# A change to a kernel

A Trainium2 kernel in raw Bass. Each change is traced through the code before it is run; then its result is given, and at the end why.

## The inputs

The reference program's inputs, by name, type and shape:

~~~text
x: float32 [8, 256, 512]
ctx_2048: float32 [8, 256, 512]
mask_Bx1x2048_bf1: bool [8, 1, 512]
mask_1x1xSxS2_fc1: float32 [1, 1, 256, 256]
mask_Bx1xSxS2_ff1: float32 [8, 1, 256, 256]
L0_xattn_Wq: float32 [256, 256]
L0_xattn_bq: float32 [256]
L0_xattn_Wk: float32 [256, 256]
L0_xattn_bk: float32 [256]
L0_xattn_Wv: float32 [256, 256]
L0_xattn_bv: float32 [256]
L1_xattn_ln1_s: float32 [512]
L1_xattn_ln1_b: float32 [512]
L1_xattn_w_qkv: float32 [512, 1536]
L1_xattn_b_qkv: float32 [1536]
L1_xattn_w_ao: float32 [512, 512]
L1_xattn_b_ao: float32 [512]
L1_xattn_ln2_s: float32 [512]
L1_xattn_ln2_b: float32 [512]
L1_xattn_w_q: float32 [512, 512]
L1_xattn_b_q: float32 [512]
L1_xattn_w_kv: float32 [512, 1024]
L1_xattn_b_kv: float32 [1024]
L1_xattn_w_co: float32 [512, 512]
L1_xattn_b_co: float32 [512]
L1_xattn_ln3_s: float32 [512]
L1_xattn_ln3_b: float32 [512]
L1_xattn_w1: float32 [512, 2048]
L1_xattn_b1: float32 [2048]
L1_xattn_w2: float32 [2048, 512]
L1_xattn_b2: float32 [512]
~~~

## The kernel

This version passes the check below. Parts that the changes do not touch are left out, as marked.

~~~python
from contextlib import ExitStack
import numpy as np
import concourse.bass as bass
from concourse import mybir
F32 = mybir.dt.float32
F32R = mybir.dt.float32r
U8 = mybir.dt.uint8
I32 = mybir.dt.int32
ALU = mybir.AluOpType
ACT = mybir.ActivationFunctionType
AX = mybir.AxisListType.X
P = 128
NB = 8
S = 256
D = 512
NH = 16
SB = S // P
DC = D // P
HG = 4
NG = NH // HG
# ... lines 21 to 31 left out
ONE_AT, FAR_AT, FAR_OFF = range(3)
# ... lines 33 to 35 left out
    def __init__(self, sem, per, before=0):
        self.sem, self.per, self.before = sem, per, before
# ... lines 38 to 47 left out
def inverse_root_step(eng, links, part, var, y, u):
# ... lines 49 to 51 left out
    if part == 0:
        linked(eng.tensor_scalar(y.bitcast(I32), var.bitcast(I32), 1, None, ALU.logical_shift_right))
        linked(eng.tensor_scalar(y.bitcast(I32), y.bitcast(I32), -1, ROOT_GUESS, ALU.mult, ALU.add))
    else:
        linked(eng.tensor_tensor(u, y, y, ALU.mult))
        linked(eng.scalar_tensor_tensor(out=u, in0=u, scalar=-0.5, in1=var, op0=ALU.mult, op1=ALU.mult))
        linked(eng.scalar_tensor_tensor(out=var if part == 3 else y, in0=u, scalar=1.5, in1=y, op0=ALU.add, op1=ALU.mult))
def layer0(nc, d, g):
    GROUPS = NB * NG
    PAIRS = GROUPS // 2
    LAG = 13
    RING, PROBS, OUTS = 4, 4, 3
    FINISH = 5
    X, ident, row, moments, ps = g["X"], g["ident"], g["row"], g["moments"], g["ps"]
    z, x_mean, x_var, six, two = g["z0"], g["x_mean"], g["x_var"], g["six"], g["two"]
    SC, ST, VB, MB = 0, 4, 6, 7
    LAST = NB - 1
    def turn_step(w):
        return 1 if w < GROUPS else 2
    def items_at(w, s):
        if s in (3, 6) and w % 2 == 0 and w // 2 + 1 < PAIRS:
            return [("q" if s == 3 else "k", w // 2 + 1, (0, 1))]
        if s == turn_step(w) and 0 <= w - 1 < GROUPS:
            return [("turn", w - 1, (0, 1))]
        if s == 6 and w % 4 == 3 and w + 1 < GROUPS:
            return [("v", (w + 1) // 2, (0, 1))]
        if s == 6 and w % 4 == 1 and w < GROUPS:
            return [("v", w // 4 * 2 + 1, (0, 1))]
        if s == 5 and w == 0:
            return [("v", 0, (0, 1))]
        return []
    head = [("k", 0), ("q", 0)]
    items = head + [x[:2] for w in range(GROUPS + 3) for s in range(8) for x in items_at(w, s) if 0 in x[2]]
    number = {x: n for n, x in enumerate(items)}
    with ExitStack() as ctx:
        def sb(name, shape, dt=F32):
            return ctx.enter_context(nc.sbuf_tensor(name, shape, dt))
        def sem(name):
            return g["whole"].enter_context(nc.semaphore("l0_" + name))
        std_a = sb("std_a", [P, SB, D])
        mean_a = sb("mean_a", [P, SB, D])
# ... lines 93 to 108 stand in the diff
        second[0] = sb("second0", [P, SB, D])
        shares_of = sb("shares_of", [P, 2, 2, D], F32R)
        scrap = sb("scrap", [P, D])
        b0 = sb("b0", [P, 2, SB])
        bv0 = sb("bv0", [P, S])
        ident_r = sb("ident_r", [P, P], F32R)
        nmax = sb("nmax", [P, 2, DC, HG])
        wide = sb("wide", [P, DC, P], F32R)
        top = sb("top", [P, 2, D], F32R)
        v = sb("v", [P, DC, NH, 4 * HD0])
        prob = sb("prob", [P, PROBS, 2, D])
# ... lines 120 to 125 stand in the diff
        wide_tops = wide[:, :, 0:2 * HG].rearrange("p j (h e) -> p j h e", e=2)
        s_set = sem("set")
        s_wk, s_wq, s_wv = sem("wk"), sem("wq"), sem("wv")
        s_ident = sem("ident")
        s_first_bits = sem("first_bits")
        s_first_c, s_first_x = sem("first_c"), sem("first_x")
        s_head = {x: sem(f"head_{x[0]}") for x in head}
        s_big = sem("big")
        s_wself = [sem(f"wself{k}") for k in range(3)]
        s_wh, s_wl = sem("w_hi"), sem("w_lo")
        s_xh, s_xl = sem("x_hi"), sem("x_lo")
        s_ch, s_cl = sem("c_hi"), sem("c_lo")
        s_load = [sem(f"load{k}") for k in range(2)]
        s_bits = sem("bits")
        s_zero = sem("zero")
        s_const = sem("const")
        s_one = sem("one")
        s_far_out = sem("far_out")
        s_first_out = {name: sem("first_out_" + name) for name in "qk"}
        s_first_in = [sem(f"first_in{p}") for p in range(2)]
        s_out = {name: sem("rows_" + name) for name in "qk"}
        s_top = [sem(f"top{p}") for p in range(2)]
        s_ring = {name: [sem(f"ring_{name}{k}") for k in range(RING)] for name in "qk"}
        s_score = sem("score")
        s_max = sem("max")
        s_hi = sem("hi")
        s_wide = sem("wide")
        s_st = sem("st")
        s_exp = sem("exp")
        s_pv = sem("pv")
        s_item = sem("item")
# ... lines 157 to 167 left out
        s_mask = sem("mask")
        s_far = sem("far")
        s_masked = sem("masked")
# ... lines 171 to 200 left out
        def regrouped(n, k):
            times, by_pool = (n - k + OUTS) // OUTS, 2 * (GROUPS - 2) // OUTS
# ... lines 203 to 210 left out
        g["gates"] = {
# ... lines 212 to 215 left out
            "turn before last": [(s_free, freed("turn", GROUPS - 2))],
            "last turn": [(s_free, freed("turn", GROUPS - 1))],
            "maxima": [(s_max, 8 * GROUPS)],
            "turned but one": [(s_st, 8 * (GROUPS - 1))],
            "turned scores": [(s_st, 8 * GROUPS)],
            "values out": [(s_vout, 2 * GROUPS)],
            "regroups": [x for k in range(OUTS) for x in regrouped(2 * GROUPS - 1, k)],
            "moments": [(s_fin, FINISH * LAST + 3)],
            "finished": [(s_fin, FINISH * NB)],
        }
    def regroup(eng, n):
        b, G, p = n // (2 * NG), n // 2 % NG, n % 2
        eng.wait_ge(s_vout, n + 1)
        if G == 0 and p == 0 and b >= 2:
            eng.wait_ge(s_fin, FINISH * (b - 2) + 3)
        done = (s_re if n < 2 * (GROUPS - 2) else s_last_re)[n % OUTS]
        for k in range(2):
            head = HG * G + 2 * p + k
            at = HD0 * (head % (NH // 2))
            base = 2 * QD * k
            eng.dma_start(d["sums0"][b % 2, head:head + 1, :], v_out[base + 2 * HD0:base + 2 * HD0 + 1, n % OUTS, :])\
               .then_inc(done, DMA)
            for j, dst in enumerate((mean_in, second)):
                eng.dma_start(dst[b % 2][at:at + HD0, G // 2, :], v_out[base + HD0 * j:base + HD0 * (j + 1), n % OUTS, :])\
                   .then_inc(done, DMA)
    def sync(eng, lead):
        def load(b):
            eng.dma_start(c_in[:, b % 2, :, :], d["ctx"][b].rearrange("(h p) t -> p h t", p=P)).then_inc(s_load[b % 2], DMA)
            eng.dma_start(X[:, b, :, :], d["x"][b].rearrange("(h p) t -> p h t", p=P)).then_inc(s_load[b % 2], DMA)
# ... lines 245 to 249 left out
        def far_out(b):
# ... lines 251 to 257 left out
            constants_out(1, far, s_far_out, 0, RING if b else 1)
        def rows_out(name, m, slots=(0, 1)):
            k, at = "qk".index(name), slice(2 * m % RING + slots[0], 2 * m % RING + slots[-1] + 1)
# ... lines 261 to 269 left out
            for part, row in ((0, 0), (0, 48), (1, 16)) if name == "q" else ((0, 0), (0, 16), (1, 48)):
                eng.dma_start(d["rows0"][k, at].rearrange("s p (i r) t -> (s p i) r t", r=ROWS)[:, row:row + HD0, :],
# ... lines 272 to 278 left out
        def first_rows_in(name, p):
            k = "qk".index(name)
# ... lines 281 to 283 left out
        def rows_in(name, n):
            k = "qk".index(name)
# ... lines 286 to 298 left out
        bits = d["mask0"].rearrange("b o t -> o b t").broadcast_to([P, NB, D])
        eng.dma_start(c_in[:, 0, :, :], d["ctx"][0].rearrange("(h p) t -> p h t", p=P)).then_inc(s_first_c, DMA)
        eng.dma_start(w0[:, :, S:2 * S], d["w0"][:, :, S:2 * S]).then_inc(s_wk, DMA)
        eng.dma_start(X[:, 0, :, :], d["x"][0].rearrange("(h p) t -> p h t", p=P)).then_inc(s_first_x, DMA)
# ... lines 303 to 314 left out
        constants_out(1, far, s_far_out, 1, 2)
# ... lines 316 to 320 left out
        constants_out(1, far, s_far_out, 2, RING)
        eng.dma_start(m_in[:, 1:, :], bits[:, 1:, :]).then_inc(s_bits, DMA)
# ... lines 323 to 340 left out
        for w in range(GROUPS + 3):
# ... lines 342 to 344 left out
            if 0 <= w - 1 < GROUPS:
                tops_in(w - 1)
            if w % NG == 3 and b >= 0 and w < GROUPS:
                shares_back(b)
            if GROUPS <= w < GROUPS + 2:
                regroup(eng, 2 * (w - 2))
            lead(w, False)
            if GROUPS <= w < GROUPS + 2:
                regroup(eng, 2 * (w - 2) + 1)
# ... lines 354 to 364 left out
            if w == GROUPS + 2:
# ... lines 366 to 371 left out
            if w == GROUPS - 2:
# ... lines 373 to 377 left out
    def tensor(eng, lead):
        def item(name, n, parts=(0, 1)):
# ... lines 380 to 390 left out
            if name in "qk":
                col = slice(P * half, P * (half + 1))
                if b == 0:
                    if half == 0 and 0 in parts:
                        eng.wait_ge(s_first_x if name == "q" else s_first_c, DMA)
                    for c in parts:
                        src = X[:, 0, c, :] if name == "q" else c_in[:, 0, c, :]
                        mm = eng.matmul(bank, (wq if name == "q" else wk)[:, c, col], src,
                                        start=(c == 0), stop=(c == SB - 1))
                else:
                    k = "qk".index(name)
# ... lines 402 to 451 left out
        def put_off(w, s):
            return w < GROUPS and 0 < s < 7 and any(x[0] != "turn" for x in items_at(w, s))
# ... lines 454 to 461 left out
        for w in range(GROUPS + 2):
            for s in range(8):
                N = 8 * w + s
                M = N - LAG
                if w < GROUPS:
# ... lines 467 to 475 left out
                if 0 <= M < 8 * GROUPS:
# ... lines 477 to 482 left out
                for m in reversed(kept if not put_off(w, s) else []):
                    if 0 <= m < 8 * GROUPS:
# ... lines 485 to 489 left out
    def vector(eng, lead):
# ... lines 491 to 497 left out
        def low_x(b, c):
            eng.wait_ge(s_xh, b)
            eng.tensor_tensor(x_lo[:, c, :], X[:, b, c, :], x_hi[:, c, :].bitcast(F32), ALU.subtract).then_inc(s_xl, 1)
# ... lines 501 to 504 left out
        def rest_of(name, m):
            k = "qk".index(name)
            eng.wait_ge(s_high[name], m + 1)
            eng.scalar_tensor_tensor(out=shares_of[:, k, 1, :], in0=bank_of(name, m), scalar=b0[:, k, m % 2:m % 2 + 1],
                                     in1=shares_of[:, k, 0, :].bitcast(F32), op0=ALU.add, op1=ALU.subtract)\
               .then_inc(evicted(name, m), 1)
        def maxima(N):
            n, j, p, at = N // 8, N % 4, N % 8 // 4, SC + 2 * (N % 2)
            eng.wait_ge(s_score, N + 1)
            eng.tensor_reduce(nmax[:, n % 2, j, 2 * p:2 * p + 2], ps[:, at:at + 2, :], AX, ALU.max,
                              negate=True).then_inc(s_max, 1)
        def spread_maxima(n):
            eng.wait_ge(s_max, 8 * n + 8)
            if n:
                made(eng, "turn", n - 1)
            else:
                eng.wait_ge(s_zero, 1)
            eng.tensor_copy(wide_tops[:, :, :, 0], nmax[:, n % 2, :, :]).then_inc(s_hi, 1)
            eng.wait_ge(s_hi, n + 1)
            eng.tensor_tensor(wide_tops[:, :, :, 1], nmax[:, n % 2, :, :],
                              wide_tops[:, :, :, 0].bitcast(F32), ALU.subtract).then_inc(s_wide, 1)
        def values(n):
            b, hf = n // 2, n % 2
            made(eng, "v", n)
            if b:
                eng.wait_ge(s_pv, 8 * (NG * (b - 1) + 2 * hf + 2))
            half = slice(NH // 2 * hf, NH // 2 * (hf + 1))
            eng.tensor_tensor(v[:, :, half, 0:HD0],
                              ps[:, MB, :].rearrange("p (c h e) -> p c h e", c=DC, e=HD0),
                              bv0[:, P * hf:P * (hf + 1)].rearrange("p (h e) -> p h e", e=HD0)[:, None, :, :]
                              .broadcast_to([P, DC, NH // 2, HD0]), ALU.add).then_inc(s_free, 1)
# ... lines 536 to 543 stand in the diff
            if b == 0 and h == 0:
                eng.wait_ge(s_const, 6 * DMA)
            eng.tensor_tensor_reduce(scrap[:], X[:, b, h, :], X[:, b, h, :], 1.0, 0.0,
                                     ALU.mult, ALU.add, sums[:, b, 1, h:h + 1]).then_inc(links.sem, 1)
            eng.wait_ge(links.sem, links.after())
        def moments_of_x(b):
            eng.reciprocal(cnt[:, b, 1:2], cnt[:, b, 0:1]).then_inc(links.sem, 1)
            eng.wait_ge(links.sem, links.after())
            eng.tensor_scalar(x_mean[:, b, :], sums[:, b, 0, :], cnt[:, b, 1:2], None, ALU.mult).then_inc(links.sem, 1)
            eng.wait_ge(links.sem, links.after())
            eng.tensor_scalar(x_var[:, b, :], sums[:, b, 1, :], cnt[:, b, 1:2], None, ALU.mult).then_inc(links.sem, 1)
            eng.wait_ge(links.sem, links.after())
            eng.tensor_tensor(sums[:, b, 2, :], x_mean[:, b, :], x_mean[:, b, :], ALU.mult).then_inc(links.sem, 1)
            eng.wait_ge(links.sem, links.after())
            eng.tensor_tensor(x_var[:, b, :], x_var[:, b, :], sums[:, b, 2, :], ALU.subtract).then_inc(links.sem, 1)
            eng.wait_ge(links.sem, links.after())
            eng.tensor_scalar(x_var[:, b, :], x_var[:, b, :], 0.0, EPS, ALU.max, ALU.add).then_inc(s_stat, 1)
        def shares(b):
            eng.wait_ge(s_z, DMA * (b + 1))
            eng.reciprocal(z[:], z[:]).then_inc(s_rz, 1)
        def positive_variance(b):
            eng.wait_ge(s_fin, FINISH * b + 3)
            eng.tensor_scalar(std_a[:], std_a[:], 0.0, None, ALU.max).then_inc(s_relu, 1)
        def normal_x(b):
            eng.wait_ge(s_root, b + 1)
            eng.reciprocal(x_var[:, b, :], x_var[:, b, :]).then_inc(links.sem, 1)
            eng.wait_ge(links.sem, links.after())
            for h in range(SB):
                ins = eng.tensor_scalar(X[:, b, h, :], X[:, b, h, :], x_mean[:, b, h:h + 1], x_var[:, b, h:h + 1],
                                        ALU.subtract, ALU.mult)
# ... lines 574 to 580 stand in the diff
            eng.bn_aggr(two[:], six[:]).then_inc(links.sem, 1)
            eng.wait_ge(links.sem, links.after())
            eng.tensor_scalar(moments[:, b, h, :], two[:], 1.0, None, ALU.mult)
        eng.memset(v[:, :, :, 2 * HD0:4 * HD0], 1.0).then_inc(s_ones, 1)
        eng.wait_ge(s_set, 2 * DMA)
        rest_of("k", 0)
        rest_of("q", 0)
        eng.wait_ge(s_ident, DMA)
        eng.tensor_copy(ident_r[:], ident[:])
        for w in range(GROUPS + 2):
            for s in range(8):
                if w < GROUPS:
                    maxima(8 * w + s)
                if w % 2 == 0 and s in (4, 7) and w // 2 + 1 < PAIRS:
                    rest_of("q" if s == 4 else "k", w // 2 + 1)
                if w == 1 and s in (2, 3):
                    low_weights(s - 2)
                if w % NG == 1 and w // NG + 1 < NB and s in (4, 5):
                    low_x(w // NG + 1, s - 4)
                if w % NG == 1 and w // NG + 1 < NB and s in (6, 7):
                    low_context(w // NG + 1, s - 6)
                if s == 7 and w % 2:
                    for x in items_at(w, 6):
                        values(x[1])
                if (w, s) == (0, 6):
                    values(0)
                if s == 7:
                    if w < GROUPS:
                        spread_maxima(w)
                b = w // NG
                if w % NG == 3 and b < NB:
                    if s in (2, 4):
                        masked_x(b, s // 2 - 1)
                if w % NG == 0 and 0 <= b - 1 < NB:
                    if s in (0, 1):
                        squares_of_x(b - 1, s)
                    if s == 3:
# ... lines 618 to 629 stand in the diff
        def late(run, m):
            if (run, m) == (0, 2):
                shares(LAST)
            if (run, m) == (0, 6):
                all_regrouped(eng, 2 * GROUPS - 1)
                eng.wait_ge(s_rw, NB * SB * DMA)
                late_product(mean_a[:], mean_in[1][:], rz[:], ALU.mult)
            if (run, m) == (0, 7):
                late_product(second[1][:], second[1][:], rz[:], ALU.mult)
            if (run, m) == (0, 9):
                eng.wait_ge(s_msq, NB)
                eng.wait_ge(s_fin, FINISH * LAST + 2)
                late_product(std_a[:], second[1][:], std_a[:], ALU.subtract)
            if (run, m) == (0, 10):
                positive_variance(LAST)
            if (run, m) == (3, 12):
                normal_x(LAST)
            if (run, m) == (4, 9):
                eng.wait_ge(s_xn, NB)
                late_product(X[:, LAST, :, :], X[:, LAST, :, :], std_a[:], ALU.mult)
            if (run, m) == (4, 10):
                eng.wait_ge(s_fin, FINISH * LAST + 4)
                late_product(X[:, LAST, :, :], X[:, LAST, :, :], mean_a[:], ALU.add)
            if run == 4 and m in (11, 12):
                last_mask(LAST, m - 11)
        return late
    def scalar(eng, lead):
        def exponentials(M):
            eng.wait_ge(s_st, M + 1)
            if M >= PROBS:
                eng.wait_ge(s_pv, M - PROBS + 1)
            eng.activation(prob[:, M % PROBS, :, :], ps[:, ST:ST + 2, :], ACT.Exp,
# ... lines 662 to 674 stand in the diff
            made(eng, name, m)
            if m:
                written(eng, name, m - 1)
            eng.activation(shares_of[:, k, 0, :], bank_of(name, m), ACT.Identity, bias=b0[:, k, m % 2:m % 2 + 1])\
               .then_inc(s_high[name], 1)
        def take_turn(n):
            made(eng, "turn", n)
            if n >= 2:
                for p in range(2):
                    eng.wait_ge(s_top[p], 2 * DMA * (n - 1))
            eng.activation(top[0:2 * HG, n % 2, :], ps[0:2 * HG, MB, :], ACT.Copy).then_inc(s_free, 1)
        def take_values(n):
            eng.wait_ge(s_pv, 4 * n + 4)
            if n >= OUTS:
                for done, value in regrouped(n - OUTS, n % OUTS):
                    eng.wait_ge(done, value)
            eng.activation(v_out[:, n % OUTS, :], ps[:, VB, :], ACT.Copy).then_inc(s_vout, 1)
        def high_x(b):
            arrived(eng, b)
            made(eng, "q", 2 * b - 1)
            eng.activation(x_hi[:], X[:, b, :, :], ACT.Copy).then_inc(s_xh, 1)
        def high_context(b):
            made(eng, "k", 2 * b - 1)
            eng.activation(c_hi[:], c_in[:, b % 2, :, :], ACT.Copy).then_inc(s_ch, 1)
        def high_weights(k):
            eng.activation(w_terms[k][0], w0[:, :, S * k:S * (k + 1)], ACT.Copy).then_inc(s_wh, 1)
        def mean_squared(b):
            eng.wait_ge(s_fin, FINISH * b + 1)
            eng.activation(std_a[:], mean_a[:], ACT.Square).then_inc(s_msq, 1)
        def roots(b):
# ... lines 705 to 708 left out
        eng.dma_start(row[:], d["row"]).then_inc(s_set, DMA)
        eng.dma_start(b0[:], d["b0"]).then_inc(s_set, DMA)
        eng.dma_start(ident[:], d["ident"]).then_inc(s_ident, DMA)
        eng.dma_start(m_in[:, 0:1, :], d["mask0"].rearrange("b o t -> o b t").broadcast_to([P, NB, D])[:, 0:1, :])\
           .then_inc(s_first_bits, DMA)
        eng.wait_ge(s_set, 2 * DMA)
        eng.activation(loaded[:], b0[:, 0, 0:1], ACT.Identity)
        eng.wait_ge(s_zero, 1)
        eng.activation(scrap[:], wide[:].rearrange("p j c -> p (j c)").bitcast(F32), ACT.Identity,
                       bias=row[:, ONE_AT:ONE_AT + 1]).then_inc(s_one, 1)
        masks(0)
        high_of("k", 0)
        high_of("q", 0)
        taken(eng, "q", 0)
        for part, at in ((0, 0), (0, 48), (1, 16)):
            eng.dma_start(d["rows0"][0, 0:1].rearrange("s p (i r) t -> (s p i) r t", r=ROWS)[:, at:at + HD0, :],
                          shares_of[0:ROWS, 0, part, :].bitcast(F32)).then_inc(s_first_out["q"], DMA)
        for w in range(GROUPS + 2):
            b = w // NG
            for s in range(8):
                M = 8 * w + s - LAG
                if w % 2 == 0 and s in (4, 7) and w // 2 + 1 < PAIRS:
                    high_of("q" if s == 4 else "k", w // 2 + 1)
                if 0 <= M < 8 * GROUPS:
                    exponentials(M)
                if s == 0 and w % NG == 2 and b + 1 < NB:
                    masks(b + 1)
                if s in (1, 5) and 0 <= w - 2 < GROUPS:
                    take_values(2 * (w - 2) + s // 4)
                if s == turn_step(w) and 0 <= w - 1 < GROUPS:
                    take_turn(w - 1)
                if w == 1 and s in (0, 1):
                    high_weights(s)
                if w % NG == 1 and b + 1 < NB:
                    if s == 2:
# ... lines 744 to 752 stand in the diff
            if (run, m) == (0, 8):
                mean_squared(LAST)
            if (run, m) == (3, 9):
                roots(LAST)
        return late
    def gpsimd(eng):
        def squares(n):
            taken(eng, "v", n)
            half = slice(NH // 2 * (n % 2), NH // 2 * (n % 2 + 1))
            vv = v[:, :, half, 0:HD0]
            eng.tensor_tensor(v[:, :, half, HD0:2 * HD0], vv, vv, ALU.mult).then_inc(s_sq, 1)
        def by_halves(out, a, b, op):
            for h in range(SB):
                ins = eng.tensor_tensor(out[:, h, :], a[:, h, :], b[:, h, :], op)
            ins.then_inc(s_fin, 1)
        def finish_shares(b, k):
            if k == 0:
                all_regrouped(eng, 2 * NG * b + 2 * NG - 1)
                eng.wait_ge(s_rw, (b + 1) * SB * DMA)
                by_halves(mean_a, mean_in[b % 2], rz, ALU.mult)
            else:
                by_halves(second[b % 2], second[b % 2], rz, ALU.mult)
        def finish_variance(b):
            eng.wait_ge(s_msq, b + 1)
            eng.wait_ge(s_fin, FINISH * b + 2)
            by_halves(std_a, second[b % 2], std_a, ALU.subtract)
        def finish_x(b, k):
            rows = X[:, b, :, :]
            if k == 0:
                eng.wait_ge(s_xn, b + 1)
                by_halves(rows, rows, std_a, ALU.mult)
            else:
                eng.wait_ge(s_fin, FINISH * b + 4)
                by_halves(rows, rows, mean_a, ALU.add)
        eng.memset(wide[:].bitcast(F32), 0.0).then_inc(s_zero, 1)
        eng.wait_ge(s_ones, 1)
        squares(0)
        for w in range(GROUPS):
# ... lines 791 to 812 stand in the diff
def attention(nc, d, g):
    STEPS, UNITS, RUNS = 16, 8, 2 * NB
    X, ident, moments, rstd, ps = g["X"], g["ident"], g["moments"], g["rstd"], g["ps"]
    SC, PT, OB, IB, TB = 0, 2, 4, 7, 6
    SCALE = float(HD1) ** -0.5
    AHEAD = [("q", 0), ("k", 0), ("q", 1), ("k", 1), ("v", 0), ("v", 1)]
    ROLES = ("q", "k", "v", "out")
    TERMS = ((0, 0), (0, 1), (1, 0))
    UNREAD = {(3, 11): 9}
    def item_at(run, m):
        if m == 1 and 0 < run < RUNS:
            return ("k", 1, run)
        if m in (3, 5) and run:
            return ("out", m // 5, run - 1)
        at = {7: ("q", 0), 9: ("k", 0), 11: ("v", 0), 13: ("v", 1), 15: ("q", 1)}
        if m in at and run + 1 < RUNS:
            return at[m] + (run + 1,)
        return None
    G0 = NB * NG
    LOTS = [(None, (0, 0, 5)), (3, (0, 5, 7)), (5, (0, 7, 8), (1, 0, 4)), (9, (1, 4, 8)), (13, (2, 0, 5)),
            (None, (2, 5, 8))]
    FIRST = {2: ((2, 0),), 3: ((2, 1),), 4: ((2, 2),), 5: ((2, 3),), 13: ((3, 0),), 14: ((3, 1),), 15: ((3, 2), (3, 3))}
    CROSS = {1: ((2, 0), (2, 1)), 2: ((2, 2), (2, 3)), 3: ((0, 0), (0, 1)), 5: ((0, 2), (0, 3)),
             6: ((1, 0), (1, 1)), 7: ((1, 2), (1, 3))}
    PLACE = ((0, 1, 2, 3), (1, 2, 0, 3))
    LATER = {9: ((3, 0),), 10: ((3, 1),), 11: ((3, 2),), 12: ((3, 3),)}
    def pieces_at(run, m):
        of = {0: FIRST, NB - 1: CROSS, NB: LATER}.get(run, {})
        return [(1 if run else 0, role, c) for role, c in of.get(m, ())]
    items = [x + (0,) for x in AHEAD] + [item_at(run, m) for run in range(RUNS + 1) for m in range(STEPS)
                                         if (run < RUNS or m in (3, 5)) and item_at(run, m)]
    number = {x: n for n, x in enumerate(items)}
    with ExitStack() as ctx:
        def sb(name, shape, dt=F32):
            return ctx.enter_context(nc.sbuf_tensor("at_" + name, shape, dt))
# ... lines 848 to 1006 left out
    def tensor(eng):
# ... lines 1008 to 1040 left out
        def item(name, n, run, parts=(0, 1)):
# ... lines 1042 to 1045 left out
            role, layer = ROLES.index(name), run // NB
# ... lines 1047 to 1109 left out
        def lead(w, s, after):
            step = 8 * (w - G0) + s
            if not after:
                if step == 2:
                    taken(eng, "q", 0, 0)
                return
            if step in (-4, -2):
                turn_x(0, (step + 4) // 2)
            if step == 0:
                gate(eng, "q weights")
            if step == 3:
                gate(eng, "last turn")
                gate(eng, "k weights")
            if step == 9:
                gate(eng, "v weights")
            ahead = [0, 1, 3, 4, 5, 6, 7, 8, 9, 10, 11, 12]
            if step in ahead:
                n, part = divmod(ahead.index(step), 2)
# ... lines 1128 to 1132 left out
        def runs(then):
# ... lines 1134 to 1137 left out
            for run in range(RUNS):
                for m in range(STEPS):
# ... lines 1140 to 1155 left out
                    for part, step in enumerate((m + 1, m)):
                        if step % 2 and item_at(run, step):
                            item(*item_at(run, step), (part,))
# ... lines 1159 to 1172 left out
    def vector(eng):
        links = Links(s_link)
        links.start(0)
        def mask_off(n):
            eng.tensor_scalar(off[:], masks[n % 2][:], 1.0, -OFF, ALU.subtract, ALU.mult).then_inc(s_off, 1)
# ... lines 1178 to 1180 left out
        def maxima(run, m):
            i, j, at = m % 2, m // 2 % 2, STEPS * run + m
            eng.wait_ge(s_score, at + 1)
            eng.scalar_tensor_tensor(out=t[:, i, :, :], in0=ps[:, SC + i, :].rearrange("p (h k) -> p h k", h=2), scalar=-SCALE,
                                     in1=masks[mask_of(run)][:, j, :][:, None, :].broadcast_to([P, 2, S]),
                                     op0=ALU.mult, op1=ALU.mult).then_inc(s_t, 1)
            eng.wait_ge(s_t, at + 1)
            for k in range(2):
                ins = eng.tensor_tensor_reduce(t[:, i, k, :], t[:, i, k, :], off[:, j, :], 1.0, NEVER,
                                               ALU.add, ALU.min, nmax[:, m % 4, k:k + 1])
            ins.then_inc(s_max, 1)
        def variances(n):
            for layer, first, last in LOTS[n][1:]:
                eng.tensor_scalar(rstd[:, layer, first:last, :], moments[:, first:last, :, 1], EPS, None, ALU.add)\
                   .then_inc(links.sem, 1)
                eng.wait_ge(links.sem, links.after())
            inverse_roots(n, 0)
        def inverse_roots(n, part):
            lot = LOTS[n][1:]
            at = slice(SB * (NB * lot[0][0] + lot[0][1]), SB * (NB * lot[-1][0] + lot[-1][2]))
            size = at.stop - at.start
            inverse_root_step(eng, links, part, rstd[:].rearrange("p n b s -> p (n b s)")[:, at], guess[:, 0, 0:size],
                              guess[:, 1, 0:size])
        def layer_norm(run):
            b = run % NB
            for s in range(SB):
                eng.tensor_scalar(xn[:, s, :], X[:, b, s, :], moments[:, b, s, 0:1],
                                  rstd[:, run // NB, b, s:s + 1], ALU.subtract, ALU.mult).then_inc(s_xn, 1)
# ... lines 1209 to 1212 left out
        def residual(run, s):
            made(eng, "out", s, run)
            rows = X[:, run % NB, s, :]
            eng.tensor_tensor(rows, out_bank(run, s), rows, ALU.add).then_inc(s_free, 1)
# ... lines 1217 to 1219 left out
            eng.tensor_tensor(rows, rows, b_rows[run // NB][:, 0, :], ALU.add).then_inc(s_part, 1)
        def statistics(run, s):
            eng.wait_ge(s_part, 2 * run + s + 1)
            eng.bn_stats(six[:], X[:, run % NB, s, :]).then_inc(links.sem, 1)
            eng.wait_ge(links.sem, links.after())
            eng.bn_aggr(moments[:, run % NB, s, :], six[:]).then_inc(links.sem, 1)
            eng.wait_ge(links.sem, links.after())
        def low_x(run, n):
            eng.wait_ge(s_x, 2 * run + n + 1)
            half = slice(2 * n, 2 * n + 2)
            eng.tensor_tensor(x_lo[:, half, :], xn[:, :, S * n:S * (n + 1)], x_hi[:, half, :].bitcast(F32),
                              ALU.subtract).then_inc(s_xlo, 1)
        def low_context(run, n):
            eng.wait_ge(s_chi, 2 * (run - NB) + n + 1)
            half = slice(2 * n, 2 * n + 2)
            eng.tensor_tensor(c_lo[:, half, :], raw_context(run - NB)[:, half, :], c_hi[:, half, :].bitcast(F32),
                              ALU.subtract).then_inc(s_clo, 1)
        def normal(run, G):
            eng.wait_ge(s_taken, NG * run + G + 1)
            eng.wait_ge(s_pv, UNITS * run + 2 * G + 2)
            if NG * run + G >= 2:
                eng.wait_ge(s_hlo, NG * run + G - 1)
            eng.tensor_tensor(h_raw[:, G % 2, :], ps[:, OB + G % 2, 0:S], rz_wide[:], ALU.mult).then_inc(s_norm, 1)
        def low_heads(run, G):
            eng.wait_ge(s_hhi, NG * run + G + 1)
            eng.scalar_tensor_tensor(out=h_lo[:, G, :], in0=h_raw[:, G % 2, :],
                                     scalar=g["b_feat"][:, 4 + run // NB, G:G + 1], in1=h_hi[:, G, :].bitcast(F32),
                                     op0=ALU.add, op1=ALU.subtract).then_inc(s_hlo, 1)
        def low_weights(layer, role, c):
            if layer == 0 and c == 0 and role < 3:
                made(eng, ROLES[role], 1, 0)
            eng.wait_ge(s_whi, 4 * (4 * layer + PLACE[layer][role]) + c + 1)
            eng.tensor_tensor(weights(1, role)[:, c, :], weights(2, role)[:, c, :],
# ... lines 1253 to 1262 stand in the diff
                high_parts(0, "q", 0)
            if step == 3:
                gate(eng, "loads")
                mask_off(0)
            if step == 5:
                high_parts(0, "k", 0)
            if step == 8:
                high_parts(0, "q", 1)
            if step == 9:
                eng.wait_ge(s_turned, 2)
                layer_norm(1)
            if step == 10:
                high_parts(0, "k", 1)
            for n in {11: (0,), 12: (1, 2), 13: (3,)}.get(step, ()):
                for c in range(2):
                    low_weights(0, n // 2, 2 * (n % 2) + c)
        def runs(late, then):
            maxima(0, 0)
            maxima(0, 1)
            for run in range(RUNS):
                for m in range(STEPS):
                    u, T = m // 2, m // 4
                    if m == 2 and run:
                        low_heads(run - 1, 3)
                    if m + 2 < STEPS:
                        maxima(run, m + 2)
                    elif run + 1 < RUNS:
                        if m + 2 == STEPS and run + 1 >= NB:
                            eng.wait_ge(s_max, STEPS * (run + 1))
                            b = run + 1 - NB
# ... lines 1293 to 1329 left out
                    for n, of in enumerate(LOTS):
                        if (run, m) == (of[0], 9):
                            variances(n)
                        if run == of[0] and m in (10, 11, 12):
                            inverse_roots(n, m - 9)
# ... lines 1335 to 1352 left out
        def roots():
            last = len(LOTS) - 1
            variances(last)
            for part in range(1, 4):
                inverse_roots(last, part)
        return lead, runs, roots
    def scalar(eng):
        def probabilities(run, m):
            T, j, p = m // 4, m // 2 % 2, m % 2
            eng.wait_ge(s_max, STEPS * run + m + 1)
            for i in range(2):
                ins = eng.activation(prob[:, m % 2, i, :], t[:, p, i, :], ACT.Exp, scale=-1.0,
                                     bias=nmax[:, m % 4, i:i + 1],
                                     accum_out=z[:, T % 2, j, 2 * p + i:2 * p + i + 1])
            ins.then_inc(s_exp, 1)
        def take(name, n, run):
# ... lines 1369 to 1374 left out
            for T in range(2):
                ins = eng.activation(low[:, k, T, :].bitcast(F32), ps[:, IB, S * T:S * (T + 1)], ACT.Identity,
                                     bias=g["b_feat"][:, 2 * layer + k, 2 * n + T:2 * n + T + 1])
            ins.then_inc(s_free, 1)
        def take_x(run, n):
            eng.wait_ge(s_turned, 2 * run + n + 1)
            gb = g["gb"][:, run // NB, :, :]
            for c in range(2 * n, 2 * n + 2):
                for dst in ((x_hi[:, c, :], raw_x(c)) if run else (first_x(c),)):
                    ins = eng.activation(dst, ps[:, TB if run else IB, S * (c % 2):S * (c % 2 + 1)], ACT.Identity,
                                         bias=gb[:, 1, c:c + 1], scale=gb[:, 0, c:c + 1])
            ins.then_inc(s_x, 1)
        def high_context(run, n):
# ... lines 1388 to 1392 left out
            eng.activation(c_hi[:, half, :], raw_context(run - NB)[:, half, :], ACT.Copy).then_inc(s_chi, 1)
        def high_heads(run, G):
# ... lines 1395 to 1399 left out
            eng.activation(h_hi[:, G, :], h_raw[:, G % 2, :], ACT.Identity,
                           bias=g["b_feat"][:, 4 + run // NB, G:G + 1]).then_inc(s_hhi, 1)
        def values(run, n):
# ... lines 1403 to 1405 left out
            eng.activation(v[:, run % 2, n, :], ps[:, IB, :], ACT.Copy).then_inc(s_free, 1)
# ... lines 1407 to 1409 left out
        def high_weights(layer, role, c):
# ... lines 1411 to 1415 left out
            eng.activation(weights(0, role)[:, c, :], weights(2, role)[:, c, :], ACT.Copy).then_inc(s_whi, 1)
        def widen(run, T):
# ... lines 1418 to 1420 left out
            eng.activation(rz_cols[:], rz[:][:, :, :, None].broadcast_to([P, SB, HG, QD]), ACT.Copy).then_inc(s_cols, 1)
        def take_spread(run, T):
# ... lines 1423 to 1425 left out
            eng.activation(rz_wide[:], ps[:, TB, 0:S], ACT.Copy).then_inc(s_taken, 1)
        def lead(w, s):
            step = 8 * (w - G0) + s
            if step == -3:
                gate(eng, "loads")
            if step in (-3, -1):
                take_x(0, (step + 3) // 2)
            if step in (1, 4, 7, 9):
                take(*AHEAD[(1, 4, 7, 9).index(step)], 0)
            if step == 11:
                values(0, 0)
            for n in {8: (0,), 10: (1,), 11: (2, 3)}.get(step, ()):
# ... lines 1438 to 1441 left out
        def runs(late, then):
            values(0, 1)
            probabilities(0, 0)
            for run in range(RUNS):
                for m in range(STEPS):
# ... lines 1447 to 1453 left out
                    if m % 4:
# ... lines 1455 to 1457 left out
                        eng.activation(probT[:, u % 2, 2 * (m % 2):2 * (m % 2) + 2, :, :]
                                       .rearrange("p h c q -> p (h c q)"), ps[:, PT + m % 2, :], ACT.Copy)\
# ... lines 1460 to 1502 left out
def mlp(nc, d, g):
    X, ident, moments, rstd, ps = g["X"], g["ident"], g["moments"], g["rstd"][:, 2, :, :], g["ps"]
# ... lines 1505 to 1511 left out
    with ExitStack() as ctx:
        def sb(name, shape, dt=F32):
            return ctx.enter_context(nc.sbuf_tensor("mlp_" + name, shape, dt))
# ... lines 1515 to 1580 left out
        def place(batch):
            return next((k, unit.index(batch)) for k, unit in enumerate(UNITS) if batch in unit)
        def parts_of_x(unit):
            return (pair_hi, pair_lo) if len(unit) > 1 else (x_hi, x_lo)
        def part_of_x(batch, k):
            unit = UNITS[place(batch)[0]]
            x = parts_of_x(unit)[k]
            return x[:, :, unit.index(batch), :] if len(unit) > 1 else x[:]
# ... lines 1589 to 1594 left out
    def tensor(eng):
# ... lines 1596 to 1660 left out
        def rest():
            for u, unit in enumerate(UNITS):
                first, ahead = u == 0, UNITS[u + 1] if u + 1 < len(UNITS) else ()
                for n in range(products(unit)):
                    if n > 2 or not first:
                        hidden(unit, n, first)
                    if n in TURNS[:len(ahead)]:
                        turn(ahead[TURNS.index(n)], 0, False)
                        turn(ahead[TURNS.index(n)], 1, False)
# ... lines 1670 to 1675 left out
    def scalar(eng):
        def take_x(batch, n, first):
# ... lines 1678 to 1685 left out
            for c in range(2):
                ins = eng.activation(whole_x(batch)[:, 2 * n + c, :], x_bank(batch, n, first)[:, S * c:S * (c + 1)],
                                     ACT.Identity, bias=g["gb"][:, 2, 1, 2 * n + c:2 * n + c + 1],
                                     scale=g["gb"][:, 2, 0, 2 * n + c:2 * n + c + 1])
            ins.then_inc(s_x.sem, 1)
        def high_x(batch):
            eng.wait_ge(s_h.sem, s_h.at(UNITS[place(batch)[0]][0] - 1, NI))
            eng.wait_ge(s_x.sem, s_x.at(batch, 2))
            eng.activation(part_of_x(batch, 0), whole_x(batch), ACT.Copy).then_inc(s_x_hi.sem, 1)
        def high_w1(n):
# ... lines 1696 to 1698 left out
            eng.activation(w1(0, n), share_in(0, n), ACT.Copy).then_inc(s_w1_hi, 1)
        def high_w2(n):
# ... lines 1701 to 1703 left out
            eng.activation(w2(0, n), share_in(1, n), ACT.Copy).then_inc(s_w2_hi, 1)
        def gelu(unit, n, first):
# ... lines 1706 to 1709 left out
            if len(unit) > 1:
                ins = eng.activation(h[:, n % RING, :, :], ps[:, HIDDEN[n % 2], :].rearrange("p (i t) -> p i t", i=2),
                                     ACT.Gelu_apprx_tanh, bias=g["b1"][:, n:n + 1])
            else:
                for i in range(2):
                    ins = eng.activation(h[:, n % RING, i, :], ps[:, HIDDEN[n % 2], S * i:S * (i + 1)],
                                         ACT.Gelu_apprx_tanh, bias=g["b1"][:, 2 * n + i:2 * n + i + 1])
# ... lines 1717 to 1724 left out
        def rest():
            for u, unit in enumerate(UNITS):
                first, ahead = u == 0, UNITS[u + 1] if u + 1 < len(UNITS) else ()
                for n in range(products(unit)):
# ... lines 1729 to 1739 left out
                    if n in TURNS[:len(ahead)]:
                        for k in range(2):
                            take_x(ahead[TURNS.index(n)], k, False)
# ... lines 1743 to 1763 left out
    def vector(eng):
        def layer_norm(batch, first):
# ... lines 1766 to 1770 left out
            for s in range(SB):
                eng.tensor_scalar(xn[:, s, :], X[:, batch, s, :], moments[:, batch, s, 0:1],
                                  rstd[:, batch, s:s + 1], ALU.subtract, ALU.mult).then_inc(s_xn.sem, 1)
# ... lines 1774 to 1805 left out
        def biased(batch):
            for s in range(SB):
                eng.tensor_tensor(X[:, batch, s, :], X[:, batch, s, :], b2[:], ALU.add).then_inc(s_biased.sem, 1)
        def rest(roots):
            for u, unit in enumerate(UNITS):
# ... lines 1811 to 1837 left out
                for j, batch in enumerate(unit):
                    for s in range(SB):
                        eng.wait_ge(s_biased.sem, s_biased.at(batch, s + 1))
                        eng.tensor_tensor(X[:, batch, s, :], ps[:, YB + SB * j + s, :], X[:, batch, s, :], ALU.add)\
# ... lines 1842 to 1845 left out
    def sync(eng):
# ... lines 1847 to 1854 left out
        for batch in range(NB):
            for s in range(SB):
                eng.wait_ge(s_res.sem, s_res.at(batch, s + 1))
                eng.dma_start(d["out"][batch].rearrange("(s p) n -> p s n", p=P)[:, s, :], X[:, batch, s, :])\
# ... lines 1859 to 1861 left out
def build(nc, d):
    with ExitStack() as ctx:
        g = {"whole": ctx}
        g["ps"] = ctx.enter_context(nc.psum_tensor("ps", [P, 8, 512], F32))
        def keep(until, name, shape, dt=F32):
            g[name] = until.enter_context(nc.sbuf_tensor(name, shape, dt))
        keep(ctx, "X", [P, NB, SB, D])
# ... lines 1869 to 1871 left out
        keep(ctx, "row", [P, 3])
# ... lines 1873 to 1926 left out
def kernel(**inputs):
# ... lines 1928 to 1939 left out
    row = np.zeros((P, 3), np.float32)
    row[:, ONE_AT] = np.where(where == 0, 1.0, 0.0)
    row[:, FAR_AT] = np.where(where == 0, FAR, 0.0)
    row[:, FAR_OFF] = np.where(where == 0, -FAR, np.where((where == 1) | (where == 2), 1.0, 0.0))
    arrays = {
# ... lines 1945 to 1947 left out
        "mask0": a["mask_Bx1x2048_bf1"].view(np.uint8),
# ... lines 1949 to 1965 left out
        "row": row,
# ... lines 1967 to 1978 left out
~~~

## The check

Each version is built for the chip and then run in the instruction-level simulator with its race detector on. The run must end, and the outputs must be finite and agree with the reference within bounds. A version can fail by a data race, a semaphore race, a deadlock, NaN or inf, wrong values, a read of memory that it has not written, or a refusal by the build. The simulator fills memory that was never written with NaN and refuses most reads of bytes that still belong to an earlier tile. The race detector takes semaphore waits and drains, with what follows from them, as order. Queue order serves between TensorE's matmuls and transposes, except in the row-tile case below; on another engine it does not order a compute instruction's write after an earlier compute instruction's read, whatever the distance. It also counts as data races, when nothing orders them, two engines on one PSUM bank and 32-partition quadrant, reads included; two matmuls from different row tiles of one tiling mode into one bank and quadrant; and two Pool instructions in which different Q7 cores both read or both write the same 16 partitions, the cores being counted from each operand's start partition. A wait on an engine's compute instruction covers its earlier compute instructions. Most reads of SBUF or PSUM bytes last written under another tensor's name are refused, padding included.

## Change 1, to the kernel above

~~~diff
--- before.py
+++ after.py
@@ -93,16 +93,16 @@
         mean_in = [None, sb("mean_in1", [P, SB, D])]
         second = [None, sb("second1", [P, SB, D])]
         rz = sb("rz", [P, SB, D])
-        mask = [None, sb("mask1", [P, D]), None]
+        mask = [None, sb("mask1", [P, D]), None, None]
         v_out = sb("v_out", [P, OUTS, D])
-        mask[0] = sb("mask0", [P, D])
+        mask[2] = sb("mask2", [P, D])
         with nc.sbuf_tensor("w_lo0", [P, SB, 3 * S], F32R) as w_lo0:
             pass
         w0 = sb("w0", [P, SB, 3 * S])
         c_in = sb("c_in", [P, 2, SB, D])
         m_in = sb("m_in", [P, NB, D], U8)
         far = sb("far", [P, D])
-        mask[2] = sb("mask2", [P, D])
+        mask[0] = sb("mask0", [P, D])
         ring = sb("ring", [P, RING, 4, D], F32R)
         q_rows, k_rows = ring[:, :, 0:2, :], ring[:, :, 2:4, :]
         mean_in[0] = sb("mean_in0", [P, SB, D])
@@ -120,6 +120,7 @@
         sums = sb("sums", [P, NB, 3, SB])
         cnt = sb("cnt", [P, NB, 2])
         loaded = sb("loaded", [P, 1])
+        mask[3] = sb("mask3", [P, D])
         x_hi, x_lo, c_hi, c_lo, w_hi0 = (g[name + "0"] for name in ("x_hi", "x_lo", "c_hi", "c_lo", "w_hi"))
         w_terms = [[w[:, :, S * k:S * (k + 1)] for w in (w_hi0, w_lo0)] for k in range(2)]
         wq, wk, wv = (w0[:, :, S * k:S * (k + 1)] for k in range(3))
@@ -536,8 +537,8 @@
         def masked_x(b, h):
             if h == 0:
                 made(eng, "q", 2 * b + 1)
-                eng.tensor_reduce(cnt[:, b, 0:1], mask[b % 3][:], AX, ALU.add)
-            eng.tensor_tensor_reduce(X[:, b, h, :], X[:, b, h, :], mask[b % 3][:], 1.0, 0.0, ALU.mult, ALU.add,
+                eng.tensor_reduce(cnt[:, b, 0:1], mask[b % 4][:], AX, ALU.add)
+            eng.tensor_tensor_reduce(X[:, b, h, :], X[:, b, h, :], mask[b % 4][:], 1.0, 0.0, ALU.mult, ALU.add,
                                      sums[:, b, 0, h:h + 1]).then_inc(links.sem, 1)
             eng.wait_ge(links.sem, links.after())
         def squares_of_x(b, h):
@@ -574,7 +575,7 @@
             ins.then_inc(s_xn, 1)
         def last_mask(b, h):
             eng.wait_ge(s_fin, FINISH * (b + 1))
-            eng.tensor_tensor(X[:, b, h, :], X[:, b, h, :], mask[b % 3][:], ALU.mult).then_inc(s_masked, 1)
+            eng.tensor_tensor(X[:, b, h, :], X[:, b, h, :], mask[b % 4][:], ALU.mult).then_inc(s_masked, 1)
             eng.wait_ge(s_masked, SB * b + h + 1)
             eng.bn_stats(six[:], X[:, b, h, :]).then_inc(links.sem, 1)
             eng.wait_ge(links.sem, links.after())
@@ -618,12 +619,14 @@
                         moments_of_x(b - 1)
                 if w % NG == 2 and 0 <= b - 1 < NB and s == 5:
                     shares(b - 1)
-                if w % NG == 0 and 0 <= b - 2 < LAST and s == 2:
+                if w % NG == 0 and 0 <= b - 2 < LAST and s == (5 if w < GROUPS else 3):
                     positive_variance(b - 2)
-                if w % NG == 0 and 0 <= b - 2 < LAST and s == (6 if w < GROUPS else 5):
+                if w % NG == 1 and 0 <= b - 2 < LAST - 1 and s == 7 or (w, s) == (GROUPS, 6):
                     normal_x(b - 2)
-                if w % NG == 1 and 0 <= b - 2 < LAST and s in ((5, 6) if w < GROUPS else (2, 3)):
-                    last_mask(b - 2, (s + 1) % 3)
+                if w % NG == 2 and 0 <= b - 2 < LAST - 1 and s in (6, 7):
+                    last_mask(b - 2, s - 6)
+                if w == GROUPS + 1 and s in (4, 5):
+                    last_mask(b - 2, s - 4)
                 lead(w, s)
         def late_product(out, a, b, op):
             eng.tensor_tensor(out, a, b, op).then_inc(s_fin, 1)
@@ -662,13 +665,13 @@
                            scale=float(HD0) ** -0.5).then_inc(s_exp, 1)
         def masks(b):
             eng.wait_ge(s_bits if b else s_first_bits, DMA)
-            if b >= 3:
-                eng.wait_ge(s_masked, SB * (b - 2))
-            eng.activation(mask[b % 3][:], m_in[:, b, :], ACT.Copy).then_inc(s_mask, 1)
+            if b >= 4:
+                eng.wait_ge(s_masked, SB * (b - 3))
+            eng.activation(mask[b % 4][:], m_in[:, b, :], ACT.Copy).then_inc(s_mask, 1)
             if b:
                 eng.wait_ge(s_far_out, 2 * DMA * (b + 2))
             eng.wait_ge(s_mask, b + 1)
-            eng.activation(far[:], mask[b % 3][:], ACT.Identity, bias=row[:, FAR_OFF:FAR_OFF + 1],
+            eng.activation(far[:], mask[b % 4][:], ACT.Identity, bias=row[:, FAR_OFF:FAR_OFF + 1],
                            scale=row[:, FAR_AT:FAR_AT + 1]).then_inc(s_far, 1)
         def high_of(name, m):
             k = "qk".index(name)
@@ -744,9 +747,9 @@
                         high_x(b + 1)
                     if s == 4:
                         high_context(b + 1)
-                if s == 6 and w % NG == 3 and 0 <= b - 1 < LAST:
-                    mean_squared(b - 1)
-                if s == 3 and w % NG == 0 and 0 <= b - 2 < LAST:
+                if s == 1 and w % NG == 0 and 0 <= b - 2 < LAST:
+                    mean_squared(b - 2)
+                if s == 5 and w % NG == 1 and 0 <= b - 2 < LAST - 1 or (w, s) == (GROUPS, 4):
                     roots(b - 2)
                 lead(w, s)
         def late(run, m):
@@ -791,22 +794,21 @@
             n, b = w - 2, w // NG
             if n >= 0:
                 regroup(eng, 2 * n)
-            if w % NG == 3 and 0 <= b - 1 < LAST:
-                finish_shares(b - 1, 0)
-                finish_shares(b - 1, 1)
-            if n >= 0 and w % NG == 3:
-                regroup(eng, 2 * n + 1)
-            if w % NG == 3 and 0 <= b - 1 < LAST:
-                finish_variance(b - 1)
+            if w % NG == 0 and 0 <= b - 2:
+                finish_variance(b - 2)
             if w % NG == 0 and 0 < b < NB:
                 squares(2 * b)
             if w % NG == 2 and b < NB:
                 squares(2 * b + 1)
-            if n >= 0 and w % NG < 3:
-                regroup(eng, 2 * n + 1)
-            if w % NG == 0 and 0 <= b - 2:
+            if w % NG == 2 and 0 <= b - 2:
                 finish_x(b - 2, 0)
                 finish_x(b - 2, 1)
+            if n >= 0:
+                regroup(eng, 2 * n + 1)
+            if w % NG == 3 and 0 <= b - 1 < LAST:
+                finish_shares(b - 1, 0)
+                finish_shares(b - 1, 1)
+        finish_variance(LAST - 1)
         finish_x(LAST - 1, 0)
         finish_x(LAST - 1, 1)
     return {"sync": sync, "tensor": tensor, "vector": vector, "scalar": scalar, "gpsimd": gpsimd}
@@ -1253,10 +1255,10 @@
                               weights(0, role)[:, c, :].bitcast(F32), ALU.subtract).then_inc(s_wlo, 1)
         def lead(w, s):
             step = 8 * (w - G0) + s
-            if step == -47:
+            if step == -37:
                 variances(0)
-            if step in (-46, -41, -40):
-                inverse_roots(0, (-46, -41, -40).index(step) + 1)
+            if step in (-35, -34, -33):
+                inverse_roots(0, (-35, -34, -33).index(step) + 1)
             if step == -6:
                 layer_norm(0)
             if step == 2:
~~~

### Trace

1. Hunks in order.
- Allocation: `mask` gains a fourth entry. `mask2` takes the old `mask0` place before `w_lo0`, and `mask0` takes the old `mask2` place. All are [P, D], 2 KiB per partition.
- `mask3` is new, after `loaded`: 2 KiB more.
- `masked_x` and `last_mask`: `b % 3` becomes `b % 4`.
- Vector loop: `positive_variance`, `normal_x` and `last_mask` move later (`std_a`, `x_var`, X).
- `masks`: the reuse wait becomes `b >= 4`, `SB * (b - 3)`.
- Scalar loop: `mean_squared` and `roots` move later.
- Pool loop: variance, x and shares are reordered, and the second regroup now comes before the shares. `finish_variance(LAST - 1)` is added after the loop.
- Attention lead: the steps of `variances(0)` and `inverse_roots(0, ...)` move.

2. Order of `s_fin`. Every wait assumes 5 increments per batch c, in the order shares 0, shares 1, variance, x 0, x 1. Pool now runs shares(c) at w=4c+7, variance(c) at 4c+8, x(c) at 4c+10, then shares(c+1) at 4c+11. For c=0 that is w=7, 8, 10, with shares(1) at 11. For c=5: 27, 28, 30. For c=6: shares at 31, then the three calls after the loop. The values are 5c+1 to 5c+5 in order, and batch 7 is done by `late`. The numbering holds.

3. Mask reuse. `masks(4)` writes slot 0 after `s_masked` >= 2, which is both halves of `last_mask(0)`. `masks(7)` writes slot 3 after `s_masked` >= 8, which is `last_mask(3)`. `masks(c+4)` is issued by Scalar at w=4c+14, s=0, and `last_mask(c)` by Vector at w=4c+10, s=6 and 7. Neither a cycle nor an early overwrite appears.

4. Does Pool's write of `mean_a` in shares(c+1, 0) come after its read in x(c, 1)? Pool order does not serve for a write after a read. Before the change, the wait of `masks(c+3)` on `s_masked` led into `s_vout`. That wait now comes at w=4c+14, too late, so another chain is needed:
- `last_mask(c, 0)` at Vector (4c+10, 6) waits `s_fin` >= 5c+5.
- At (4c+10, 7), `spread_maxima(4c+10)` follows and increments `s_wide`.
- The turn of that group needs its spread, and Scalar's `take_turn(4c+10)` at (4c+11, 1) waits `made(eng, "turn", n)`.
- Scalar's `take_values(2(4c+9)+1)` at (4c+11, 5) comes later and raises `s_vout` to 2(4c+9)+2.
- Pool's second regroup at w=4c+11 waits for exactly that, by `eng.wait_ge(s_vout, n + 1)`, and now stands before `finish_shares`.
For c=0 the numbers are Vector (10, 6), turn 10, values 19, `s_vout` 20, shares(1) at w=11. The moved regroup closes this. The Tensor lines that wait on `s_wide` are left out; the dependence is that of the turn on its operand.

5. `std_a`. `mean_squared(c+1)` writes it after `s_fin` >= 5c+6, past x(c, 0) at 5c+4. `finish_variance` waits `s_msq` and `s_fin` 5c+2. `positive_variance` waits 5c+3. The body of `roots` is left out, but it is called after `positive_variance`: (4c+8, 5) then (4c+9, 5), and at the tail (32, 3) then (32, 4). `finish_x` waits `s_xn`, and `normal_x` waits `s_root`. The chain is whole.

6. `second` and `mean_in`. Regroup of batch c+2, first at Pool w=4c+10, waits `s_fin` >= 5c+3. Variance(c) ran at w=4c+8 on the same Pool queue, so the wait can be met, and it covers the read of `second` and the earlier read of `mean_in`.

7. Can Pool stall Scalar and close a cycle? At w=8, Pool waits `s_vout` 13, given at Scalar (8, 1), then `s_msq` 1, given later in that same s. Scalar's value take at (9, 5) needs only Pool's first regroup of w=8. At w=10, x(0) waits for `normal_x(0)` at Vector (9, 7), which waits for roots at Scalar (9, 5). That step first needs values 15, hence the regroup of 12, which is Pool's first at w=8. Vector has issued all maxima of w=9 and its spread by then. `last_mask(0)` at (10, 6) waits for x(0), whose earlier needs are values 16 at Scalar (10, 1) and squares(5) from Vector (9, 7). No cycle.

8. The tail. Vector (32, 3) waits `s_fin` 33. Pool needs `s_msq` 7 from Scalar (32, 1), which needs `s_fin` 31 from shares(6) at w=31. Shares(6) needs regroups to 55 and follows regroup 59, whose `s_vout` 60 comes at Scalar (31, 5). Values 60 at (32, 1) need regroup 57, Pool's second at w=30 after x(5), fed by `normal_x(5)` at (29, 7). Roots then come at (32, 4), `normal_x(6)` at (32, 6), and `last_mask(6)` at (33, 4) and (33, 5) with b-2=6 and h=0, 1. The first clauses stop at c=5, so nothing runs twice. `late` writes `mean_a` after Vector's wait for 35.

9. `variances(0)` reads moments of batches 0 to 4. Step -37 is w=27, s=3. `last_mask(4)` runs at (26, 6) and (26, 7), its final `tensor_scalar` with no increment. The Trainium skill says the DRAIN that follows each Vector op does not make a same-engine read-after-write safe, so a wait or an explicit drain must stand between. At (27, 2), `masked_x(6, 0)` increments `links.sem` and waits for it, which covers the earlier write. The inverse root parts fall at (27, 5), (27, 6) and (27, 7), well before `layer_norm(0)` at step -6. The old step -47, (26, 1), would have read batch 4 too early, and it was moved.

10. `two` and `six` between halves: the next `last_mask` waits `s_masked` of its own later multiply before `bn_stats`, covering the earlier readers.

11. Life of the mask bytes. Batch 6 used old slot 0 and now uses slot 2, placed exactly where slot 0 was. Batch 7 used `mask1` in the early block beside `rz`. It now uses `mask3` at the upper end, read by `late` at run 4, m=11 and 12. Do attention's tensors reach those bytes by then? Their allocations are left out, so this cannot be settled. The end position past all other layer 0 tensors is consistent with bytes above them. Batch 6's mask is read two steps later than before, (33, 4) and (33, 5); its neighbour `v_out` is itself read by regroups at w=33.

12. Space grows by 2 KiB. The total cannot be formed because the `keep` lines are left out. Printed layer 0 buffers with X come to under 200 KiB, against about 208 KiB usable by the Trainium skill's SBUF page. `mask3` is written by `masks(3)` before `masked_x(3)`, under its own name, and operand types are unchanged.

13. Weighing: order, counts and tail waits all close on printed lines. The riskiest access in them is Pool's overwrite of `mean_a`, closed by the second regroup's `s_vout` wait. What remains is whether `mask3` stays untouched until run 4 and whether hidden buffers leave 2 KiB. A pass is expected; an overlap with attention would show as a data race or a refused read.

Verdict before the run: it passes the check (chance of passing: 71 in 100).

### Result

The version read memory that it had not written, or went out of bounds.

~~~text
RuntimeError: Attempt to read data for sbuf tensor mask3 (id: 59) accessed memory that's potentially conflicting with
  - at_rz_wide (line 849, 
~~~

## Trying a fix

The message, cut after "line 849,", says that a read of `mask3` touches bytes that conflict with attention's `at_rz_wide`. Step 11 raised this overlap but left it open. `last_mask` uses `mask[b % 4]`, and 7 % 4 = 3, so batch 7's mask lies in the slot allocated after `loaded`. `late` reads it at run 4, m = 11 and 12, likely after `take_spread` has written `rz_wide` during earlier runs. Before the change, 7 % 3 = 1 put that mask in `mask1`, beside `rz`. The added line `mask[3] = sb("mask3", [P, D])` set the fault off. A repair must give batch 7's mask bytes that last until run 4. `mask1`'s place has the same size and did so before; slot 1's last reader, `last_mask(5)`, ends at (30, 7). No other slot is read by `late`.

~~~diff
--- before.py
+++ after.py
@@ -94,5 +94,5 @@
         second = [None, sb("second1", [P, SB, D])]
         rz = sb("rz", [P, SB, D])
-        mask = [None, sb("mask1", [P, D]), None, None]
+        mask = [None, None, None, sb("mask3", [P, D])]
         v_out = sb("v_out", [P, OUTS, D])
         mask[2] = sb("mask2", [P, D])
@@ -121,5 +121,5 @@
         cnt = sb("cnt", [P, NB, 2])
         loaded = sb("loaded", [P, 1])
-        mask[3] = sb("mask3", [P, D])
+        mask[1] = sb("mask1", [P, D])
         x_hi, x_lo, c_hi, c_lo, w_hi0 = (g[name + "0"] for name in ("x_hi", "x_lo", "c_hi", "c_lo", "w_hi"))
         w_terms = [[w[:, :, S * k:S * (k + 1)] for w in (w_hi0, w_lo0)] for k in range(2)]
~~~

Batch 7's mask returns to the bytes that held it before the change, so attention's tensors should leave it alone until run 4. Both tensors are 2 KiB per partition, so the total and every other address stay. The upper place now serves batches 1 and 5 only. A hidden early load over those bytes could race with the read at (30, 7), and batch 6's later reads at (33, 4) and (33, 5) may hide a second fault. A pass is likelier. Chance of passing: 76 in 100.

The patched version passed the check.

The run confirms that swapping the two places removes the refused read and leaves no race that the check reports; the patched version was not run on a chip. This cures the fault: the last mask again has bytes that outlive layer 0, with no wait added. All four slots and the later steps stay, so nothing of the change is given up. No other printed place needs mending. Where `take_spread` falls rests on left-out lines, which the try marked only by "likely"; the cut message does not name the batch or the read either.

## Why change 1 failed

The deciding rule comes from the check and the message: most reads of SBUF or PSUM bytes last written under another tensor's name are refused, and this one was. Before the change, batch 7's mask was protected by its place, in the early block that holds `rz`, `mean_in1` and `second1`, which `late` also reads. No wait on `s_masked` could replace that.

On a chip, if attention's write comes first, as is likely, at least part of the last batch would be multiplied by reciprocals instead of its mask.

The trace in hindsight. Step 11 reached the place and let it go. It held that the end position "is consistent with bytes above them", meaning above attention's tensors. That was assumed. The diff itself argued otherwise: batch 7's mask had stood among the tensors that `late` still reads, while those allocated after that block are mostly layer 0's working set. Moving the one mask that outlives layer 0 out of that block was the thing to doubt. Step 13 named this risk and still forecast a pass.

Step 12 left the total open. The patched version's pass shows that the four masks do fit.

Step 10 is loose: `last_mask` waits on `s_masked` before `bn_stats` rewrites `six`, which covers the earlier readers only because the multiply comes after them on Vector. That conclusion holds.

To carry over. When a buffer ring changes its modulus or its allocation places, work out which slot the last batch gets and whether that slot lies among the tensors kept for the late readers, since a later phase may reuse the rest under other names.
